# A change to a kernel

A Trainium2 kernel in Tile for eight cores. Each change is traced through the code before it is run; then its result is given, and at the end why.

## The inputs

From the reference program:

~~~python
kernel_name = 'mk_xattn_seq_d1_seqx_r4_6f484b'
~~~

The reference program's inputs, by name, type and shape, before any split over the cores:

~~~text
x: bfloat16 [16, 256, 256]
ctx_1024: bfloat16 [16, 256, 256]
L0_xattn_sa_wq: bfloat16 [256, 256]
L0_xattn_sa_bq: bfloat16 [256]
L0_xattn_sa_wk: bfloat16 [256, 256]
L0_xattn_sa_bk: bfloat16 [256]
L0_xattn_sa_wv: bfloat16 [256, 256]
L0_xattn_sa_bv: bfloat16 [256]
L0_xattn_sa_wo: bfloat16 [256, 256]
L0_xattn_sa_bo: bfloat16 [256]
L0_xattn_ca_wq: bfloat16 [256, 256]
L0_xattn_ca_bq: bfloat16 [256]
L0_xattn_ca_wk: bfloat16 [256, 256]
L0_xattn_ca_bk: bfloat16 [256]
L0_xattn_ca_wv: bfloat16 [256, 256]
L0_xattn_ca_bv: bfloat16 [256]
L0_xattn_ca_wo: bfloat16 [256, 256]
L0_xattn_ca_bo: bfloat16 [256]
L0_xattn_ln1_g: bfloat16 [256]
L0_xattn_ln1_b: bfloat16 [256]
L0_xattn_ln2_g: bfloat16 [256]
L0_xattn_ln2_b: bfloat16 [256]
L0_xattn_ln3_g: bfloat16 [256]
L0_xattn_ln3_b: bfloat16 [256]
L0_xattn_router_w: bfloat16 [256, 8]
L0_xattn_router_b: bfloat16 [8]
L0_xattn_e_w1: bfloat16 [8, 256, 1024]
L0_xattn_e_b1: bfloat16 [8, 1024]
L0_xattn_e_w2: bfloat16 [8, 1024, 256]
L0_xattn_e_b2: bfloat16 [8, 256]
~~~

## The kernel

This version passes the check below. Parts that the changes do not touch are left out, as marked.

~~~python
from concourse import bass, mybir
import concourse.tile as tile
from concourse.libnrt import PhysicalAddress, get_dma_mask_from_physical, logical_to_physical_core_id
from concourse.masks import make_identity
F32 = mybir.dt.float32
BF = mybir.dt.bfloat16
F16 = mybir.dt.float16
I32 = mybir.dt.int32
U32 = mybir.dt.uint32
ACT = mybir.ActivationFunctionType
ALU = mybir.AluOpType
AX = mybir.AxisListType
ET = mybir.EngineType
H, HD, D, FF, E = 16, 16, 256, 1024, 8
SHIFT = 20.0
def input_shard_spec():
    c = ("core_a", "core_b", "hbm")
    return {"x": (c, None, None), "ctx_1024": (c, None, None)}
def kernel(tc, ins, outs):
    nc = tc.nc
    P = 128
    NT = 4
    T = NT * P
    NS = 2 * T
    out = outs[0]
    I = lambda n: ins["L0_xattn_" + n]
    import contextlib
    with contextlib.ExitStack() as st:
        cp = st.enter_context(tc.sbuf_pool(name="const", bufs=1))
        wk = st.enter_context(tc.sbuf_pool(name="work", bufs=2))
        aps = contextlib.ExitStack()
        pa = aps.enter_context(tc.psum_pool(name="psa", bufs=2))
        ident = cp.tile([P, P], BF, name="ident")
        make_identity(nc, ident[:])
        ones = cp.tile([P, P], BF, name="ones")
        nc.vector.memset(ones[:], 1.0)
        msk = cp.tile([P, 8], F32, name="msk")
# ... lines 38 to 42 left out
        mhalf = cp.tile([P, 2], F32, name="mhalf")
        nc.vector.memset(mhalf[:], -0.5)
        shiftc = cp.tile([P, 1], F32, name="shiftc")
        nc.vector.memset(shiftc[:], -SHIFT)
        e0 = cp.tile([P, P], BF, name="e0")
        nc.vector.memset(e0[:], 0.0)
        nc.vector.memset(e0[0:1, :], 1.0)
        def load_w(name, eng):
            t = cp.tile([P, 2, D], BF, name="w_" + name)
            eng.dma_start(out=t[:], in_=I(name).rearrange("(a p) f -> p a f", p=P))
            return t
        x_sb = cp.tile([P, NT, D], BF, name="in_x")
        c_sb = cp.tile([P, NT, D], BF, name="in_c")
        xv = ins["x"].rearrange("b (i p) d -> p b i d", p=P)
        cv = ins["ctx_1024"].rearrange("b (i p) d -> p b i d", p=P)
        W = {}
        bc = {}
        def load_bc(n, eng, width=D):
            t = cp.tile([P, width], BF, name="bc_" + n)
            eng.dma_start(out=t[:], in_=I(n)[:].partition_broadcast(P))
            bc[n] = t
        cols0 = cp.tile([4, P], BF, name="cols0")
        colsA = cp.tile([12, P], BF, name="colsA")
        colsB = cp.tile([64, P], BF, name="colsB")
        def load_col(t, j, n, eng):
            eng.dma_start(out=t[2 * j:2 * j + 2, :], in_=I(n).rearrange("(a p) -> a p", p=P))
# ... lines 69 to 91 left out
        rw = cp.tile([P, 2, E], BF, name="rw")
        nc.sync.dma_start(out=rw[:], in_=I("router_w").rearrange("(a p) e -> p a e", p=P))
        b2 = cp.tile([E, D], BF, name="b2")
        nc.sync.dma_start(out=b2[:], in_=I("e_b2")[:, :])
        w1 = [cp.tile([P, 2, FF], BF, name=f"w1_{e}") for e in range(E)]
        w2 = [cp.tile([P, 8, D], BF, name=f"w2_{e}") for e in range(E)]
        st.enter_context(tc.manual_schedule(engines={ET.PE, ET.Activation, ET.DVE, ET.Pool}))
        ident16 = cp.tile([P, P], F16, name="ident16")
        nc.gpsimd.tensor_copy(ident16[:], ident[:])
        tri = cp.tile([P, P], BF, name="tri")
        nc.gpsimd.affine_select(out=tri[:], in_=ones[:], compare_op=ALU.is_gt, fill=0.0,
                                base=0, pattern=[[1, P]], channel_multiplier=-1)
        iota_s = cp.tile([P, T], F16, name="iota_s")
        nc.gpsimd.iota(iota_s[:], pattern=[[1, T]], base=1, channel_multiplier=0,
                       allow_small_or_imprecise_dtypes=True)
        iota_e = cp.tile([P, E], F32, name="iota_e")
        nc.gpsimd.iota(iota_e[:], pattern=[[1, E]], base=0, channel_multiplier=0,
                       allow_small_or_imprecise_dtypes=True)
        sid = cp.tile([P, NS // P], F32, name="sid")
        nc.gpsimd.iota(sid[:], pattern=[[P, NS // P]], base=1, channel_multiplier=1,
                       allow_small_or_imprecise_dtypes=True)
        colS = cp.tile([P, 4], F32, name="colS")
        colA = cp.tile([P, 12], F32, name="colA")
        colB = cp.tile([P, 64], F32, name="colB")
        CB = {"sa_bq": 0, "sa_bk": 2, "ca_bq": 4, "ca_bk": 6, "ln1_g": 8, "ln1_b": 10, "ln2_g": 12, "ln2_b": 14}
        def col(n, g):
            k = CB[n] + g
            return colS[:, k:k + 1] if k < 4 else colA[:, k - 4:k - 3]
        def cols_T(src, n, dst):
            ps = pa.tile([P, n], BF, name="pcol", tag="M")
            nc.tensor.transpose(ps[:], src[:], ident[:n, :n])
            nc.vector.tensor_copy(dst[:], ps[:])
        def pair_T(src, dst, b, act=False):
            ps = pa.tile([P, 2, 2, P], BF, name="tp", tag="M")
            for i in range(2):
                for a in range(2):
                    nc.tensor.transpose(ps[:, a, i, :], src[:, 2 * b + i, a * P:(a + 1) * P], ident[:])
            o = dst[:, :, b * 256:(b + 1) * 256]
            i = ps[:].rearrange("p a i t -> p a (i t)")
            if act:
                nc.scalar.copy(o, i)
            else:
                nc.vector.tensor_copy(o, i)
        def proj_T(wt, srcT, g, tsl, dst, bias, act=False):
            n = tsl.stop - tsl.start
            ps = pa.tile([P, 512], F32, name="pj", tag="M")
            for a in range(2):
                nc.tensor.matmul(ps[:, :n], lhsT=wt[:, a, g * P:(g + 1) * P], rhs=srcT[:, a, tsl],
                                 start=(a == 0), stop=(a == 1))
            if act:
                nc.scalar.activation(dst, ps[:, :n], ACT.Identity, bias=bias)
            else:
                nc.vector.tensor_scalar(out=dst, in0=ps[:, :n], scalar1=bias, scalar2=None, op0=ALU.add)
        def proj_V(wt, srcT, V, bv, b):
            ps = pa.tile([P, 2, D], F32, name="pv", tag="M")
            for i in range(2):
                for a in range(2):
                    nc.tensor.matmul(ps[:, i, :], lhsT=srcT[:, a, (2 * b + i) * P:(2 * b + i + 1) * P],
                                     rhs=wt[:, a, :], start=(a == 0), stop=(a == 1))
            nc.vector.tensor_tensor(out=V[:, 2 * b:2 * b + 2, :, 0:HD],
                                    in0=ps[:].rearrange("p i (h e) -> p i h e", h=H),
                                    in1=bv[:].rearrange("p (h e) -> p h e", h=H).unsqueeze(1).to_broadcast(
                                        [P, 2, H, HD]), op=ALU.add)
        att = contextlib.ExitStack()
        ap_ = att.enter_context(tc.sbuf_pool(name="attn", bufs=1))
        xT = ap_.tile([P, 2, T], BF, name="xT")
        cT = ap_.tile([P, 2, T], BF, name="cT")
        Qs = ap_.tile([P, 2, T], BF, name="Qs")
        Qc = ap_.tile([P, 2, T], BF, name="Qc")
        Kb = [ap_.tile([P, 2, T], BF, name=f"Kb{k}") for k in range(2)]
        Ks = ap_.tile([P, H, T], BF, name="Ks")
        Kc32 = ap_.tile([P, H, T // 2], F32, name="Kc")
        Kc = Kc32[:].bitcast(BF)
        Vs = ap_.tile([P, NT, H, HD + 1], BF, name="Vs")
        Vc = ap_.tile([P, NT, H, HD + 1], BF, name="Vc")
        x1T = ap_.tile([P, 2, T], BF, name="x1T")
        x2 = cp.tile([P, NT, D], BF, name="x2")
        x2T = cp.tile([P, 2, T], BF, name="x2T")
        nc.gpsimd.memset(Vs[:, :, :, HD:HD + 1], 1.0)
        nc.gpsimd.memset(Vc[:, :, :, HD:HD + 1], 1.0)
        nc.gpsimd.memset(Kc32[:], 0.0)
        yst32 = [cp.tile([P, 2, T // 2], F32, name=f"yst{k}") for k in range(3)]
        yst = [t[:].bitcast(BF) for t in yst32]
        def mask_K(K, kb, u):
            for h in (2 * u, 2 * u + 1):
                nc.vector.tensor_scalar(out=K[:, h, :], in0=kb[:, h // 8, :], scalar1=msk[:, h % 8:h % 8 + 1],
                                        scalar2=None, op0=ALU.mult)
        def spread_K():
            v = Kc.rearrange("p (g j) t -> p j g t", j=8)
            for j in range(8):
                r = slice(HD * j, HD * j + HD)
                nc.sync.dma_start(out=v[r, j], in_=Kb[1][r, :, :])
            load_experts()
        def load_experts():
            for e in range(E):
                nc.sync.dma_start(out=w1[e][:], in_=I("e_w1")[e].rearrange("(a p) f -> p a f", p=P))
                nc.sync.dma_start(out=w2[e][:], in_=I("e_w2")[e].rearrange("(a p) d -> p a d", p=P))
        class Post:
            def __init__(self, b, O, wo, bo, res, g, bb, dstT, tail=False, split=False):
                self.__dict__.update(b=b, O=O, wo=wo, bo=bo, res=res, g=g, bb=bb, dstT=dstT, tail=tail, split=split, ps={})
            def norm(self):
                rec = wk.tile([P, 2, H], F32, name="rec")
                nc.vector.reciprocal(rec[:], self.O[:, :, :, HD])
                self.on = wk.tile([P, 2, D], BF, name="on")
                nc.vector.tensor_tensor(out=self.on[:].rearrange("p q (h e) -> p q h e", h=H),
                                        in0=self.O[:, :, :, 0:HD],
                                        in1=rec[:].unsqueeze(3).to_broadcast([P, 2, H, HD]), op=ALU.mult)
            def tr(self):
                self.oT = wk.tile([P, 2, 2, P], BF, name="oT")
                if self.tail:
                    for q in range(2):
                        ps = pa.tile([P, 2, P], BF, name="tp", tag="S")
                        for a in range(2):
                            nc.tensor.transpose(ps[:, a, :], self.on[:, q, a * P:(a + 1) * P], ident[:])
                        (nc.vector.tensor_copy if q else nc.scalar.copy)(self.oT[:, q], ps[:])
                    return
                ps = pa.tile([P, 2, 2, P], BF, name="tp", tag="M")
                for q in range(2):
                    for a in range(2):
                        nc.tensor.transpose(ps[:, q, a, :], self.on[:, q, a * P:(a + 1) * P], ident[:])
                nc.vector.tensor_copy(self.oT[:], ps[:])
            def pre(self, q):
                if q == 0 or self.tail:
                    self.psb = pa.tile([P, 2, D], F32, name="pw", tag="M")
                self.ps[q] = self.psb[:, q, :]
                nc.tensor.matmul(self.ps[q], lhsT=e0[:], rhs=bc[self.bo][:], start=True, stop=False)
                self.res(self.ps[q], 2 * self.b + q)
            def wo_(self):
                for q in range(2):
                    if not self.tail:
                        self.pre(q)
                    for a in range(2):
                        nc.tensor.matmul(self.ps[q], lhsT=self.oT[:, q, a, :], rhs=self.wo[:, a, :],
                                         start=False, stop=(a == 1))
                self.mv = wk.tile([P, 2, 2], F32, name="mv")
                stats = wk.tile([P, 2, 6], F32, name="stats")
                self.rstd = wk.tile([P, 2], F32, name="rstd")
                for q in range(2):
                    nc.vector.bn_stats(stats[:, q, :], self.ps[q])
                for q in range(2):
                    nc.vector.bn_aggr(self.mv[:, q, :], stats[:, q, :])
                nc.vector.tensor_scalar(out=self.rstd[:], in0=self.mv[:, :, 1], scalar1=1e-5, scalar2=None,
                                        op0=ALU.add)
                nc.gpsimd.tensor_tensor(out=self.rstd[:], in0=self.rstd[:], in1=mhalf[:], op=ALU.pow)
            def z_(self):
                self.z = wk.tile([P, 2, D], BF, name="z")
                for q in range(2):
                    nc.vector.tensor_scalar(out=self.z[:, q, :], in0=self.ps[q], scalar1=self.mv[:, q, 0:1],
                                            scalar2=self.rstd[:, q:q + 1], op0=ALU.subtract, op1=ALU.mult)
            def trz(self):
                pss = [pa.tile([P, 2, P], BF, name="tz", tag="S" if self.tail else "M") for a in range(2)]
                for q in range(2):
                    for a in range(2):
                        nc.tensor.transpose(pss[a][:, q, :], self.z[:, q, a * P:(a + 1) * P], ident[:])
                for a in range(2):
                    o = self.dstT[:, a, self.b * 256:(self.b + 1) * 256]
                    i = pss[a][:].rearrange("p q t -> p (q t)")
                    if self.split and a == 0:
                        nc.scalar.activation(o, i, ACT.Identity, bias=col(self.bb, a), scale=col(self.g, a))
                    else:
                        nc.vector.tensor_scalar(out=o, in0=i, scalar1=col(self.g, a), scalar2=col(self.bb, a),
                                                op0=ALU.mult, op1=ALU.add)
        def res_sa(ps, i):
            nc.tensor.matmul(ps, lhsT=ident[:], rhs=x_sb[:, i, :], start=False, stop=False)
        def res_ca(ps, i):
            for a in range(2):
                nc.tensor.matmul(ps[:, a * P:(a + 1) * P], lhsT=x1T[:, a, i * P:(i + 1) * P], rhs=ident[:],
                                 start=False, stop=False)
        def q_ca(b, g):
            sl = slice(b * 256, b * 256 + 256)
            proj_T(W["ca_wq"], x1T, g, sl, Qc[:, g, sl], col("ca_bq", g), act=(b == 0 and g == 0))
        def warm(n):
            ps = pa.tile([P, 512], F32, name="warm", tag="S")
            for _ in range(n):
                nc.tensor.matmul(ps[:], lhsT=ident[:], rhs=w1[0][:, 0, 0:512], start=True, stop=True)
        lg = cp.tile([P, NT, E], F32, name="lg")
        mx = cp.tile([P, NT, 8], F32, name="mx")
        ix = cp.tile([P, NT, 8], U32, name="ix")
        def logits(b):
            plg = pa.tile([P, 2, E], F32, name="plg", tag="M")
            for q in range(2):
                i = 2 * b + q
                for a in range(2):
                    nc.tensor.matmul(plg[:, q, :], lhsT=x2T[:, a, i * P:(i + 1) * P], rhs=rw[:, a, :],
                                     start=(a == 0), stop=(a == 1))
            nc.vector.tensor_tensor(out=lg[:, 2 * b:2 * b + 2], in0=plg[:],
                                    in1=bc["router_b"][:].unsqueeze(1).to_broadcast([P, 2, E]), op=ALU.add)
            for q in range(2):
                nc.vector.max(mx[:, 2 * b + q, :], lg[:, 2 * b + q, :])
            for q in range(2):
                nc.vector.max_index(ix[:, 2 * b + q, :], mx[:, 2 * b + q, :], lg[:, 2 * b + q, :])
        def x2_rows(b, act=False):
            ps = pa.tile([P, 2, 2, P], BF, name="tx", tag="M")
            for q in range(2):
                i = 2 * b + q
                for a in range(2):
                    nc.tensor.transpose(ps[:, q, a, :], x2T[:, a, i * P:(i + 1) * P], ident[:])
            o = x2[:, 2 * b:2 * b + 2, :]
            i = ps[:].rearrange("p q a d -> p q (a d)")
            if act:
                nc.scalar.copy(o, i)
            else:
                nc.vector.tensor_copy(o, i)
        units = []
        for Q, K, V, causal in ((Qs, Ks, Vs, True), (Qc, Kc, Vc, False)):
            for b in range(2):
                for u in range(8):
                    units.append((Q, K, V, causal, b, u))
        NU = len(units)
        pt = {}
        Ot = {}
        def scores(n):
            Q, K, V, causal, b, u = units[n]
            S = pa.tile([P, 2, 512], F32, name="S", tag="S")
            w = 384 if causal else 512
            for j in range(2):
                h = 2 * u + j
                for kt in range(2):
                    q0 = kt * P if causal else 0
                    nq = 256 - q0
                    nc.tensor.matmul(S[:, j, kt * 256:kt * 256 + nq],
                                     lhsT=K[:, h, b * 256 + kt * P: b * 256 + kt * P + P],
                                     rhs=Q[:, h // 8, b * 256 + q0: b * 256 + 256],
                                     start=True, stop=True, skip_group_check=True)
            p = ap_.tile([P, 2, w], BF, name="p", tag="p", bufs=4)
            pt[n] = p
            nc.scalar.activation(p[:], S[:, :, 0:w], ACT.Exp, bias=shiftc[:], scale=0.25)
            if causal:
                pm = p[:].rearrange("p j (c s) -> p j c s", s=P)[:, :, 0:3:2, :]
                nc.gpsimd.affine_select(out=pm, in_=pm, compare_op=ALU.is_ge, fill=0.0, base=0,
                                        pattern=[[0, 2], [0, 2], [1, P]], channel_multiplier=-1)
        def av(n):
            Q, K, V, causal, b, u = units[n]
            if n % 8 == 0:
                Ot[n // 8] = pa.tile([P, 2, 512], F32, name="o", tag="O", bufs=1)
            O = o_view(n // 8)
            p = pt.pop(n)
            for j in range(2):
                h = 2 * u + j
                for qt in range(2):
                    kts = [0] if (causal and qt == 0) else [0, 1]
                    for kt in kts:
                        o0 = kt * 256 + (qt * P if not (causal and kt == 1) else 0)
                        nc.tensor.matmul(O[:, qt, h, :], lhsT=p[:, j, o0:o0 + P], rhs=V[:, 2 * b + kt, h, :],
                                         start=(kt == kts[0]), stop=(kt == kts[-1]))
        def o_view(k):
            return Ot[k][:, :, 0:H * (HD + 1)].rearrange("p q (h e) -> p q h e", h=H)
        full = slice(0, T)
        pair_T(x_sb, xT, 0)
        pair_T(x_sb, xT, 1, act=True)
        cols_T(cols0, 4, colS)
        proj_T(W["sa_wq"], xT, 0, full, Qs[:, 0, :], col("sa_bq", 0))
        proj_T(W["sa_wk"], xT, 0, full, Kb[0][:, 0, :], col("sa_bk", 0), act=True)
        mask_K(Ks, Kb[0], 0)
        proj_T(W["sa_wq"], xT, 1, full, Qs[:, 1, :], col("sa_bq", 1), act=True)
        scores(0)
        mask_K(Ks, Kb[0], 1)
        proj_T(W["sa_wk"], xT, 1, full, Kb[0][:, 1, :], col("sa_bk", 1), act=True)
        scores(1)
        mask_K(Ks, Kb[0], 2)
        mask_K(Ks, Kb[0], 3)
        proj_V(W["sa_wv"], xT, Vs, bc["sa_bv"], 0)
        posts = {}
        def start_post(k):
            b = k % 2
            if k < 2:
                posts[k] = Post(b, o_view(k), W["sa_wo"], "sa_bo", res_sa, "ln1_g", "ln1_b", x1T, split=(k == 0))
            else:
                posts[k] = Post(b, o_view(k), W["ca_wo"], "ca_bo", res_ca, "ln2_g", "ln2_b", x2T, tail=(k == 3), split=(k == 3))
            if k == 3:
                posts[k].pre(0)
                posts[k].pre(1)
            posts[k].norm()
        todo = {n: [] for n in range(NU + 1)}
        def at(n, f, *args, **kw):
            todo[n].append(lambda: f(*args, **kw))
        for u in range(4, 8):
            at(u - 4, mask_K, Ks, Kb[0], u)
        at(0, cols_T, colsA, 12, colA)
        at(1, pair_T, c_sb, cT, 0)
        at(2, pair_T, c_sb, cT, 1)
        at(3, proj_T, W["ca_wk"], cT, 0, full, Kb[1][:, 0, :], col("ca_bk", 0))
        at(4, proj_T, W["ca_wk"], cT, 1, full, Kb[1][:, 1, :], col("ca_bk", 1))
        at(4, spread_K)
        at(5, proj_V, W["sa_wv"], xT, Vs, bc["sa_bv"], 1)
        at(6, proj_V, W["ca_wv"], cT, Vc, bc["ca_bv"], 0)
        at(12, proj_V, W["ca_wv"], cT, Vc, bc["ca_bv"], 1)
        for k in range(3):
            at(16 + k, nc.gpsimd.memset, yst32[k][:], 0.0)
        at(20, cols_T, colsB, 64, colB)
        for k in range(3):
            n0 = 8 * k + 8
            at(n0 + 1, lambda k=k: posts[k].tr())
            at(n0 + 2, lambda k=k: posts[k].wo_())
            at(n0 + 4, lambda k=k: posts[k].z_())
            at(n0 + 5, lambda k=k: posts[k].trz())
            if k < 2:
                todo[n0 + 5] += [(lambda k=k, g=g: q_ca(k, g)) for g in range(2)]
        at(30, x2_rows, 0)
        at(31, logits, 0)
        for n in range(NU):
            if n + 2 < NU:
                scores(n + 2)
            if n >= 1:
                av(n - 1)
                if n % 8 == 0:
                    start_post(n // 8 - 1)
            for f in todo[n]:
                f()
        av(NU - 1)
        start_post(3)
        posts[3].tr()
        posts[3].wo_()
        warm(4)
        posts[3].z_()
        posts[3].trz()
        logits(1)
        x2_rows(1, act=True)
        warm(2)
        att.close()
        rt = st.enter_context(tc.sbuf_pool(name="route", bufs=1, reuse_waits="tile"))
        ixf = rt.tile([P, 2, NT], F32, name="ixf")
        nc.vector.tensor_copy(ixf[:], ix[:, :, 0:2].rearrange("p i k -> p k i"))
        M12 = rt.tile([P, 2, NT, E], BF, name="M12")
        C12 = rt.tile([P, 2, NT, E], BF, name="C12")
        ie_b = iota_e[:].unsqueeze(1).unsqueeze(1).to_broadcast([P, 2, NT, E])
        ix_b = ixf[:].unsqueeze(3).to_broadcast([P, 2, NT, E])
        nc.vector.tensor_tensor(out=M12[:], in0=ie_b, in1=ix_b, op=ALU.is_equal)
        M = rt.tile([P, NT, E], BF, name="M")
        C = rt.tile([P, NT, E], BF, name="C")
        nc.vector.tensor_tensor(out=M[:], in0=M12[:, 0], in1=M12[:, 1], op=ALU.add)
        ex = rt.tile([P, NT, 8], F32, name="ex")
        nc.gpsimd.tensor_tensor(out=ex[:], in0=mx[:], in1=mx[:, :, 0:1].to_broadcast([P, NT, 8]), op=ALU.subtract)
        nc.scalar.activation(ex[:], ex[:], ACT.Exp)
        ptot = pa.tile([P, 2, E], F32, name="ptot", tag="M")
        for i in range(NT):
            nc.tensor.matmul(ptot[:, 0, :], lhsT=ones[:], rhs=M[:, i], start=(i == 0), stop=(i == NT - 1))
        ppos = pa.tile([P, NT, E], F32, name="ppos", tag="M")
        for i in range(NT):
            for j in range(i + 1):
                nc.tensor.matmul(ppos[:, i, :], lhsT=(tri if j == i else ones)[:], rhs=M[:, j, :],
                                 start=(j == 0), stop=(j == i))
        nc.vector.tensor_tensor(out=C12[:], in0=ie_b, in1=ix_b, op=ALU.is_gt)
        toti = rt.tile([1, 2, E], I32, name="toti")
        nc.vector.tensor_scalar(out=toti[:, 0, :], in0=ptot[0:1, 0, :], scalar1=1.0, scalar2=float(T),
                                op0=ALU.max, op1=ALU.min)
        nc.vector.tensor_tensor(out=C[:], in0=C12[:, 0], in1=C12[:, 1], op=ALU.add)
        sme = rt.tile([P, NT], F32, name="sme")
        dp = rt.tile([P, NT], F32, name="dp")
        nc.vector.tensor_reduce(out=sme[:], in_=ex[:], axis=AX.X, op=ALU.add)
        nc.vector.tensor_tensor(out=dp[:], in0=ex[:, :, 1], in1=ex[:, :, 0], op=ALU.subtract)
        p1 = rt.tile([P, NT, E], F32, name="p1")
        nc.vector.scalar_tensor_tensor(out=p1[:], in0=ppos[:], scalar=1.0, in1=M[:],
                                       op0=ALU.add, op1=ALU.mult)
        nc.vector.reciprocal(sme[:], sme[:])
        nc.vector.tensor_tensor(out=dp[:], in0=dp[:], in1=sme[:], op=ALU.mult)
        nc.scalar.activation(dp[:], dp[:], ACT.Exp)
        poff = pa.tile([P, E], F32, name="poff", tag="M")
        for i in range(NT):
            nc.tensor.matmul(poff[:], lhsT=ones[:], rhs=C[:, i], start=(i == 0), stop=(i == NT - 1))
        warm(3)
        tot = rt.tile([P, E], F32, name="tot")
        offi = toti[:, 1, :]
        why = "counts and offsets are clamped on the vector engine before the load"
        def regs(eng, row):
            _, vals = nc.values_load_multi_w_load_instructions(
                toti[0:1, row, :], engines=[eng], min_val=0 if row else 1, max_val=NS if row else T,
                skip_runtime_bounds_check_because=why)
            return vals
# ... lines 461 to 464 left out
        def shape_regs(e):
            r = nc.tensor.shape_register(e)
            nc.tensor.move_shape([r], [[(1, cnt_pe[e])]])
            a = nc.scalar.shape_register(e)
            nc.scalar.move_shape([a], [[(1, cnt_act[e])]])
            v = nc.vector.shape_register(e)
            nc.vector.move_shape([v], [[(1, cnt_dve[e])]])
            shp[e] = (r, a, v)
        NST = NS // P
        yT = rt.tile([P, 2, NS + T], BF, name="yT")
        sel, pd, xg, hT, py = {}, {}, {}, {}, {}
        def open_pp():
            aps.close()
            return st.enter_context(tc.psum_pool(name="psm", bufs=2, reuse_waits="tile"))
        def make_sel(e):
            v = shp[e][2]
            sel[e] = wk.tile([P, NT, T], BF, name="sel", tag="sel", bufs=2)
            for i in range(NT):
                nc.vector.tensor_scalar(out=sel[e][:, i, :].shape_from_register(v),
                                        in0=iota_s[:].shape_from_register(v),
                                        scalar1=p1[:, i, e:e + 1], scalar2=None, op0=ALU.is_equal)
        def disp_mm(e, a, i):
            r = shp[e][0]
            if i == 0:
                pd[e, a] = pp.tile([P, 512], F32, name=f"pd{a}", tag=f"D{a}", bufs=1)
            nc.tensor.matmul(pd[e, a][:].shape_from_register(r), lhsT=x2[:, i, a * P:(a + 1) * P],
                             rhs=sel[e][:, i, :].shape_from_register(r), start=(i == 0), stop=(i == NT - 1))
        def disp_cp(e, a):
            v = shp[e][2]
            xg[e, a] = wk.tile([P, T], BF, name=f"xg{a}", tag=f"xg{a}", bufs=2)
            nc.vector.tensor_copy(xg[e, a][:].shape_from_register(v), pd[e, a][:].shape_from_register(v))
        def l1(e, ft):
            r, a_, _ = shp[e]
            if ft == 0:
                hT[e] = wk.tile([P, 8, T], BF, name="hT", tag="hT", bufs=2)
            ps = pp.tile([P, 512], F32, name="ph", tag="M", bufs=4)
            for a in range(2):
                nc.tensor.matmul(ps[:, :].shape_from_register(r), lhsT=w1[e][:, a, ft * P:(ft + 1) * P],
                                 rhs=xg[e, a][:].shape_from_register(r), start=(a == 0), stop=(a == 1))
            nc.scalar.activation(hT[e][:, ft, :].shape_from_register(a_), ps[:, :].shape_from_register(a_),
                                 ACT.Gelu, bias=colB[:, e * 8 + ft:e * 8 + ft + 1])
        def l2(e, ft):
            r = shp[e][0]
            if ft == 0:
                py[e] = pp.tile([P, 2, 512], F32, name="py", tag="S", bufs=1)
            for a in range(2):
                nc.tensor.matmul(py[e][:, a, :].shape_from_register(r), lhsT=w2[e][:, ft, a * P:(a + 1) * P],
                                 rhs=hT[e][:, ft, :].shape_from_register(r), start=(ft == 0), stop=(ft == 7))
        def y_out(e):
            a_ = shp[e][1]
            for a in range(2):
                nc.scalar.activation(yst[e % 3][:, a, :].shape_from_register(a_),
                                     py[e][:, a, :].shape_from_register(a_), ACT.Copy)
        def y_place(e):
            nc.vector.tensor_copy(yT[:, :, bass.ds(off_last if e == E - 1 else off_dve[e], T)], yst[e % 3])
        Comb = rt.tile([P, NST, T], BF, name="Comb")
        def comb_parts(s, eng):
            c0 = wk.tile([P, 2, T], BF, name="c0", tag="c0" if eng is nc.vector else "c1")
            yield eng.tensor_scalar(out=c0[:], in0=srow[:], scalar1=sid[:, s:s + 1], scalar2=None, op0=ALU.is_equal)
            yield eng.tensor_tensor(out=c0[:], in0=c0[:], in1=wrow[:], op=ALU.mult)
            yield eng.tensor_tensor(out=Comb[:, s, :], in0=c0[:, 0], in1=c0[:, 1], op=ALU.add)
        def row(src, idn, dst, k):
            ps = pp.tile([P, 512], F32, name="prow", tag="M", bufs=4)
            for i in range(NT):
                nc.tensor.matmul(ps[:, i * P:(i + 1) * P], lhsT=src[:, k, i:i + 1].to_broadcast([P, P]),
                                 rhs=idn[:], start=True, stop=True)
            nc.vector.tensor_copy(dst[:, k, :], ps[:])
# ... lines 532 to 550 left out
        wts = rt.tile([P, 2, NT], F32, name="wts")
        wd2 = rt.tile([P, 2, NT, E], F32, name="wd2")
        wd = rt.tile([P, NT, E], BF, name="wd")
        sm = rt.tile([P, 2, NT, E], F32, name="sm")
        slot = rt.tile([P, 2, NT], F32, name="slot")
        wts16 = rt.tile([P, 2, NT], BF, name="wts16")
        slot16 = rt.tile([P, 2, NT], F16, name="slot16")
        srow = rt.tile([P, 2, T], F16, name="srow")
        wrow = rt.tile([P, 2, T], BF, name="wrow")
        wdT = rt.tile([E, NT, P], BF, name="wdT")
        p2 = rt.tile([P, NT, E], F32, name="p2")
        def prep():
            nc.vector.tensor_scalar(out=wts[:, 0], in0=dp[:], scalar1=1.0, scalar2=None, op0=ALU.add)
            nc.vector.reciprocal(wts[:, 0], wts[:, 0])
            nc.vector.tensor_tensor(out=wts[:, 1], in0=dp[:], in1=wts[:, 0], op=ALU.mult)
            nc.vector.tensor_copy(wts16[:], wts[:])
            nc.gpsimd.tensor_tensor(out=p2[:], in0=p1[:], in1=tot[:].unsqueeze(1).to_broadcast([P, NT, E]),
                                    op=ALU.add)
            nc.gpsimd.tensor_tensor(out=sm[:], in0=M12[:], in1=p2[:].unsqueeze(1).to_broadcast([P, 2, NT, E]),
                                    op=ALU.mult)
            nc.gpsimd.tensor_tensor(out=wd2[:], in0=M12[:], in1=wts[:].unsqueeze(3).to_broadcast([P, 2, NT, E]),
                                    op=ALU.mult)
            nc.gpsimd.tensor_tensor(out=wd[:], in0=wd2[:, 0], in1=wd2[:, 1], op=ALU.add)
        def prep2():
            nc.vector.tensor_reduce(out=slot[:], in_=sm[:], axis=AX.X, op=ALU.add)
            nc.vector.tensor_copy(slot16[:], slot[:])
        def prep_wd():
            pwt = pp.tile([E, NT, P], BF, name="pwt", tag="M", bufs=4)
            for i in range(NT):
                nc.tensor.transpose(pwt[:, i, :], wd[:, i, :], ident[:])
            nc.vector.tensor_copy(wdT[:], pwt[:])
        ysb = rt.tile([P, NST, D], BF, name="ysb")
        pc = {}
        def y_rows(s):
            ps = pp.tile([P, 2, P], BF, name="pyt", tag=f"D{s % 2}", bufs=1)
            for a in range(2):
                nc.tensor.transpose(ps[:, a, :], yT[:, a, s * P:(s + 1) * P], ident[:])
            psv = ps[:].rearrange("p a d -> p (a d)")
            if s % 2:
                nc.vector.tensor_copy(ysb[:, s, :], psv)
            else:
                nc.scalar.copy(ysb[:, s, :], psv)
        def combine_head(i):
            pc[i] = pp.tile([P, 512], F32, name="pc", tag="M", bufs=4)[:, :D]
            nc.tensor.matmul(pc[i], lhsT=ident[:], rhs=x2[:, i, :], start=True, stop=False)
            nc.tensor.matmul(pc[i], lhsT=wdT[:, i, :], rhs=b2[:], start=False, stop=False)
        def combine(i, tiles):
            for s in tiles:
                nc.tensor.matmul(pc[i], lhsT=Comb[:, s, i * P:(i + 1) * P], rhs=ysb[:, s, :],
                                 start=False, stop=(s == NST - 1))
# ... lines 601 to 652 left out
        mine = [rt.tile([P, D], BF, name=f"mine{i}") for i in range(NT)]
        every = [rt.tile([P, 8, D], BF, name=f"every{i}") for i in range(NT)]
# ... lines 655 to 658 left out
                def phys(r):
                    return logical_to_physical_core_id(arm.logical - rank + r, arm.node_id_4, trn_type="TRN2")
# ... lines 661 to 671 left out
        with tc.collective(replica_groups=[list(range(8))], shared_outs=[t[:] for t in every], sems=NT) as cc:
            mv3, rs3, tmp3 = {}, {}, {}
            for i in range(NT + 1):
                k = i - 1
                if i < NT:
                    ps = pc[i]
                    combine(i, range(half, NST))
                    st3 = wk.tile([P, 6], F32, name="st3")
                    nc.vector.bn_stats(st3[:], ps)
                    mv3[i] = wk.tile([P, 2], F32, name="mv3")
                    rs3[i] = wk.tile([P, 1], F32, name="rs3")
                    tmp3[i] = wk.tile([P, D], F32, name="tmp3")
# ... lines 684 to 696 left out
~~~

## The check

Each version is built for the chip and then run in the instruction-level simulator with its race detector on. The run must end, and the outputs must be finite and agree with the reference within bounds. A version can fail by a data race, a semaphore race, a deadlock, NaN or inf, wrong values, a read of memory that it has not written, or a refusal by the build. The simulator fills memory that was never written with NaN and refuses most reads of bytes that still belong to an earlier tile. Tile gives a tile its slot at its first write; tiles of one tag take their slots in the order in which the code first writes them, while other ready work may be reordered; a deadlock over slots is found when the kernel is built. The race detector takes semaphore waits and drains, with what follows from them, as order. Queue order serves between TensorE's matmuls and transposes, except in the row-tile case below; on another engine it does not order a compute instruction's write after an earlier compute instruction's read, whatever the distance. It also counts as data races, when nothing orders them, two engines on one PSUM bank and 32-partition quadrant, reads included; two matmuls from different row tiles of one tiling mode into one bank and quadrant; and two Pool instructions in which different Q7 cores both read or both write the same 16 partitions, the cores being counted from each operand's start partition. A wait on an engine's compute instruction covers its earlier compute instructions. Most reads of SBUF or PSUM bytes last written under another tensor's name are refused, padding included.

## Change 1, to the kernel above

~~~diff
--- before.py
+++ after.py
@@ -172,10 +172,9 @@
         nc.gpsimd.memset(Kc32[:], 0.0)
         yst32 = [cp.tile([P, 2, T // 2], F32, name=f"yst{k}") for k in range(3)]
         yst = [t[:].bitcast(BF) for t in yst32]
-        def mask_K(K, kb, u):
-            for h in (2 * u, 2 * u + 1):
-                nc.vector.tensor_scalar(out=K[:, h, :], in0=kb[:, h // 8, :], scalar1=msk[:, h % 8:h % 8 + 1],
-                                        scalar2=None, op0=ALU.mult)
+        def mask_K(K, kb, h):
+            nc.vector.tensor_scalar(out=K[:, h, :], in0=kb[:, h // 8, :], scalar1=msk[:, h % 8:h % 8 + 1],
+                                    scalar2=None, op0=ALU.mult)
         def spread_K():
             v = Kc.rearrange("p (g j) t -> p j g t", j=8)
             for j in range(8):
@@ -187,69 +186,57 @@
                 nc.sync.dma_start(out=w1[e][:], in_=I("e_w1")[e].rearrange("(a p) f -> p a f", p=P))
                 nc.sync.dma_start(out=w2[e][:], in_=I("e_w2")[e].rearrange("(a p) d -> p a d", p=P))
         class Post:
-            def __init__(self, b, O, wo, bo, res, g, bb, dstT, tail=False, split=False):
-                self.__dict__.update(b=b, O=O, wo=wo, bo=bo, res=res, g=g, bb=bb, dstT=dstT, tail=tail, split=split, ps={})
-            def norm(self):
-                rec = wk.tile([P, 2, H], F32, name="rec")
-                nc.vector.reciprocal(rec[:], self.O[:, :, :, HD])
-                self.on = wk.tile([P, 2, D], BF, name="on")
-                nc.vector.tensor_tensor(out=self.on[:].rearrange("p q (h e) -> p q h e", h=H),
-                                        in0=self.O[:, :, :, 0:HD],
-                                        in1=rec[:].unsqueeze(3).to_broadcast([P, 2, H, HD]), op=ALU.mult)
+            def __init__(self, i, O, wo, bo, res, g, bb, dstT, tail):
+                self.__dict__.update(i=i, O=O, wo=wo, bo=bo, res=res, g=g, bb=bb, dstT=dstT, tail=tail)
+                if tail:
+                    self.pre()
+                rec = wk.tile([P, H], F32, name="rec")
+                nc.vector.reciprocal(rec[:], O[:, :, HD])
+                self.on = wk.tile([P, D], BF, name="on")
+                nc.vector.tensor_tensor(out=self.on[:].rearrange("p (h e) -> p h e", h=H), in0=O[:, :, 0:HD],
+                                        in1=rec[:].unsqueeze(2).to_broadcast([P, H, HD]), op=ALU.mult)
             def tr(self):
-                self.oT = wk.tile([P, 2, 2, P], BF, name="oT")
+                self.oT = wk.tile([P, 2, P], BF, name="oT")
+                ps = pa.tile([P, 2, P], BF, name="tp", tag="S" if self.tail else "M")
+                for a in range(2):
+                    nc.tensor.transpose(ps[:, a, :], self.on[:, a * P:(a + 1) * P], ident[:])
+                nc.vector.tensor_copy(self.oT[:], ps[:])
+            def pre(self):
+                self.ps = pa.tile([P, D], F32, name="pw", tag="M")[:]
+                nc.tensor.matmul(self.ps, lhsT=e0[:], rhs=bc[self.bo][:], start=True, stop=False)
+                self.res(self.ps, self.i)
+            def wo_(self):
+                if not self.tail:
+                    self.pre()
+                for a in range(2):
+                    nc.tensor.matmul(self.ps, lhsT=self.oT[:, a, :], rhs=self.wo[:, a, :],
+                                     start=False, stop=(a == 1))
+                self.mv = wk.tile([P, 2], F32, name="mv")
+                stats = wk.tile([P, 6], F32, name="stats")
+                self.rstd = wk.tile([P, 1], F32, name="rstd")
+                nc.vector.bn_stats(stats[:], self.ps)
+                nc.vector.bn_aggr(self.mv[:], stats[:])
+                nc.vector.tensor_scalar(out=self.rstd[:], in0=self.mv[:, 1:2], scalar1=1e-5, scalar2=None,
+                                        op0=ALU.add)
+                nc.gpsimd.tensor_tensor(out=self.rstd[:], in0=self.rstd[:], in1=mhalf[:, 0:1], op=ALU.pow)
+            def z_(self):
+                self.z = wk.tile([P, D], BF, name="z")
+                nc.vector.tensor_scalar(out=self.z[:], in0=self.ps, scalar1=self.mv[:, 0:1],
+                                        scalar2=self.rstd[:], op0=ALU.subtract, op1=ALU.mult)
+            def trz(self):
                 if self.tail:
-                    for q in range(2):
-                        ps = pa.tile([P, 2, P], BF, name="tp", tag="S")
-                        for a in range(2):
-                            nc.tensor.transpose(ps[:, a, :], self.on[:, q, a * P:(a + 1) * P], ident[:])
-                        (nc.vector.tensor_copy if q else nc.scalar.copy)(self.oT[:, q], ps[:])
-                    return
-                ps = pa.tile([P, 2, 2, P], BF, name="tp", tag="M")
-                for q in range(2):
-                    for a in range(2):
-                        nc.tensor.transpose(ps[:, q, a, :], self.on[:, q, a * P:(a + 1) * P], ident[:])
-                nc.vector.tensor_copy(self.oT[:], ps[:])
-            def pre(self, q):
-                if q == 0 or self.tail:
-                    self.psb = pa.tile([P, 2, D], F32, name="pw", tag="M")
-                self.ps[q] = self.psb[:, q, :]
-                nc.tensor.matmul(self.ps[q], lhsT=e0[:], rhs=bc[self.bo][:], start=True, stop=False)
-                self.res(self.ps[q], 2 * self.b + q)
-            def wo_(self):
-                for q in range(2):
-                    if not self.tail:
-                        self.pre(q)
-                    for a in range(2):
-                        nc.tensor.matmul(self.ps[q], lhsT=self.oT[:, q, a, :], rhs=self.wo[:, a, :],
-                                         start=False, stop=(a == 1))
-                self.mv = wk.tile([P, 2, 2], F32, name="mv")
-                stats = wk.tile([P, 2, 6], F32, name="stats")
-                self.rstd = wk.tile([P, 2], F32, name="rstd")
-                for q in range(2):
-                    nc.vector.bn_stats(stats[:, q, :], self.ps[q])
-                for q in range(2):
-                    nc.vector.bn_aggr(self.mv[:, q, :], stats[:, q, :])
-                nc.vector.tensor_scalar(out=self.rstd[:], in0=self.mv[:, :, 1], scalar1=1e-5, scalar2=None,
-                                        op0=ALU.add)
-                nc.gpsimd.tensor_tensor(out=self.rstd[:], in0=self.rstd[:], in1=mhalf[:], op=ALU.pow)
-            def z_(self):
-                self.z = wk.tile([P, 2, D], BF, name="z")
-                for q in range(2):
-                    nc.vector.tensor_scalar(out=self.z[:, q, :], in0=self.ps[q], scalar1=self.mv[:, q, 0:1],
-                                            scalar2=self.rstd[:, q:q + 1], op0=ALU.subtract, op1=ALU.mult)
-            def trz(self):
-                pss = [pa.tile([P, 2, P], BF, name="tz", tag="S" if self.tail else "M") for a in range(2)]
-                for q in range(2):
-                    for a in range(2):
-                        nc.tensor.transpose(pss[a][:, q, :], self.z[:, q, a * P:(a + 1) * P], ident[:])
+                    pss = [pa.tile([P, P], BF, name="tz", tag="S")[:] for a in range(2)]
+                else:
+                    t = pa.tile([P, 2, P], BF, name="tz", tag="M")
+                    pss = [t[:, a, :] for a in range(2)]
                 for a in range(2):
-                    o = self.dstT[:, a, self.b * 256:(self.b + 1) * 256]
-                    i = pss[a][:].rearrange("p q t -> p (q t)")
-                    if self.split and a == 0:
-                        nc.scalar.activation(o, i, ACT.Identity, bias=col(self.bb, a), scale=col(self.g, a))
+                    nc.tensor.transpose(pss[a], self.z[:, a * P:(a + 1) * P], ident[:])
+                for a in range(2):
+                    o = self.dstT[:, a, self.i * P:(self.i + 1) * P]
+                    if self.tail and a == 0:
+                        nc.scalar.activation(o, pss[a], ACT.Identity, bias=col(self.bb, a), scale=col(self.g, a))
                     else:
-                        nc.vector.tensor_scalar(out=o, in0=i, scalar1=col(self.g, a), scalar2=col(self.bb, a),
+                        nc.vector.tensor_scalar(out=o, in0=pss[a], scalar1=col(self.g, a), scalar2=col(self.bb, a),
                                                 op0=ALU.mult, op1=ALU.add)
         def res_sa(ps, i):
             nc.tensor.matmul(ps, lhsT=ident[:], rhs=x_sb[:, i, :], start=False, stop=False)
@@ -257,9 +244,15 @@
             for a in range(2):
                 nc.tensor.matmul(ps[:, a * P:(a + 1) * P], lhsT=x1T[:, a, i * P:(i + 1) * P], rhs=ident[:],
                                  start=False, stop=False)
-        def q_ca(b, g):
-            sl = slice(b * 256, b * 256 + 256)
-            proj_T(W["ca_wq"], x1T, g, sl, Qc[:, g, sl], col("ca_bq", g), act=(b == 0 and g == 0))
+        def q_ca(i):
+            ps = pa.tile([P, 2, P], F32, name="pq", tag="M")
+            for g in range(2):
+                for a in range(2):
+                    nc.tensor.matmul(ps[:, g, :], lhsT=W["ca_wq"][:, a, g * P:(g + 1) * P],
+                                     rhs=x1T[:, a, i * P:(i + 1) * P], start=(a == 0), stop=(a == 1))
+            for g in range(2):
+                nc.vector.tensor_scalar(out=Qc[:, g, i * P:(i + 1) * P], in0=ps[:, g, :],
+                                        scalar1=col("ca_bq", g), scalar2=None, op0=ALU.add)
         def warm(n):
             ps = pa.tile([P, 512], F32, name="warm", tag="S")
             for _ in range(n):
@@ -267,146 +260,131 @@
         lg = cp.tile([P, NT, E], F32, name="lg")
         mx = cp.tile([P, NT, 8], F32, name="mx")
         ix = cp.tile([P, NT, 8], U32, name="ix")
-        def logits(b):
-            plg = pa.tile([P, 2, E], F32, name="plg", tag="M")
-            for q in range(2):
-                i = 2 * b + q
-                for a in range(2):
-                    nc.tensor.matmul(plg[:, q, :], lhsT=x2T[:, a, i * P:(i + 1) * P], rhs=rw[:, a, :],
-                                     start=(a == 0), stop=(a == 1))
-            nc.vector.tensor_tensor(out=lg[:, 2 * b:2 * b + 2], in0=plg[:],
-                                    in1=bc["router_b"][:].unsqueeze(1).to_broadcast([P, 2, E]), op=ALU.add)
-            for q in range(2):
-                nc.vector.max(mx[:, 2 * b + q, :], lg[:, 2 * b + q, :])
-            for q in range(2):
-                nc.vector.max_index(ix[:, 2 * b + q, :], mx[:, 2 * b + q, :], lg[:, 2 * b + q, :])
-        def x2_rows(b, act=False):
-            ps = pa.tile([P, 2, 2, P], BF, name="tx", tag="M")
-            for q in range(2):
-                i = 2 * b + q
-                for a in range(2):
-                    nc.tensor.transpose(ps[:, q, a, :], x2T[:, a, i * P:(i + 1) * P], ident[:])
-            o = x2[:, 2 * b:2 * b + 2, :]
-            i = ps[:].rearrange("p q a d -> p q (a d)")
+        def logits(i):
+            plg = pa.tile([P, E], F32, name="plg", tag="M")
+            for a in range(2):
+                nc.tensor.matmul(plg[:], lhsT=x2T[:, a, i * P:(i + 1) * P], rhs=rw[:, a, :],
+                                 start=(a == 0), stop=(a == 1))
+            nc.vector.tensor_tensor(out=lg[:, i], in0=plg[:], in1=bc["router_b"][:], op=ALU.add)
+            nc.vector.max(mx[:, i, :], lg[:, i, :])
+            nc.vector.max_index(ix[:, i, :], mx[:, i, :], lg[:, i, :])
+        def x2_rows(i, act=False):
+            ps = pa.tile([P, 2, P], BF, name="tx", tag="M")
+            for a in range(2):
+                nc.tensor.transpose(ps[:, a, :], x2T[:, a, i * P:(i + 1) * P], ident[:])
+            src = ps[:].rearrange("p a d -> p (a d)")
             if act:
-                nc.scalar.copy(o, i)
+                nc.scalar.copy(x2[:, i, :], src)
             else:
-                nc.vector.tensor_copy(o, i)
+                nc.vector.tensor_copy(x2[:, i, :], src)
+        ORDER = (1, 3, 0, 2)
         units = []
         for Q, K, V, causal in ((Qs, Ks, Vs, True), (Qc, Kc, Vc, False)):
-            for b in range(2):
-                for u in range(8):
-                    units.append((Q, K, V, causal, b, u))
+            for i in ORDER:
+                kts = (0,) if causal and i % 2 == 0 else (0, 1)
+                nh = 8 // len(kts)
+                for u in range(H // nh):
+                    units.append((Q, K, V, causal, i, kts, range(u * nh, u * nh + nh)))
         NU = len(units)
-        pt = {}
-        Ot = {}
+        pt, Ot = {}, {}
         def scores(n):
-            Q, K, V, causal, b, u = units[n]
-            S = pa.tile([P, 2, 512], F32, name="S", tag="S")
-            w = 384 if causal else 512
-            for j in range(2):
-                h = 2 * u + j
-                for kt in range(2):
-                    q0 = kt * P if causal else 0
-                    nq = 256 - q0
-                    nc.tensor.matmul(S[:, j, kt * 256:kt * 256 + nq],
-                                     lhsT=K[:, h, b * 256 + kt * P: b * 256 + kt * P + P],
-                                     rhs=Q[:, h // 8, b * 256 + q0: b * 256 + 256],
+            Q, K, V, causal, i, kts, heads = units[n]
+            S = pa.tile([P, 1024], F32, name="S", tag="S")
+            c = 0
+            for h in heads:
+                for kt in kts:
+                    k0 = (i // 2) * 256 + kt * P
+                    nc.tensor.matmul(S[:, c:c + P], lhsT=K[:, h, k0:k0 + P],
+                                     rhs=Q[:, h // 8, i * P:(i + 1) * P],
                                      start=True, stop=True, skip_group_check=True)
-            p = ap_.tile([P, 2, w], BF, name="p", tag="p", bufs=4)
+                    c += P
+            p = ap_.tile([P, len(heads), len(kts), P], BF, name="p", tag="p", bufs=4)
             pt[n] = p
-            nc.scalar.activation(p[:], S[:, :, 0:w], ACT.Exp, bias=shiftc[:], scale=0.25)
+            nc.scalar.activation(p[:].rearrange("p h k q -> p (h k q)"), S[:], ACT.Exp, bias=shiftc[:], scale=0.25)
             if causal:
-                pm = p[:].rearrange("p j (c s) -> p j c s", s=P)[:, :, 0:3:2, :]
+                pm = p[:, :, len(kts) - 1, :]
                 nc.gpsimd.affine_select(out=pm, in_=pm, compare_op=ALU.is_ge, fill=0.0, base=0,
-                                        pattern=[[0, 2], [0, 2], [1, P]], channel_multiplier=-1)
+                                        pattern=[[0, len(heads)], [1, P]], channel_multiplier=-1)
         def av(n):
-            Q, K, V, causal, b, u = units[n]
-            if n % 8 == 0:
-                Ot[n // 8] = pa.tile([P, 2, 512], F32, name="o", tag="O", bufs=1)
-            O = o_view(n // 8)
+            Q, K, V, causal, i, kts, heads = units[n]
+            if heads[0] == 0:
+                Ot[causal, i] = pa.tile([P, H * (HD + 1)], F32, name="o", tag="O")
+            O = Ot[causal, i][:].rearrange("p (h e) -> p h e", h=H)
             p = pt.pop(n)
-            for j in range(2):
-                h = 2 * u + j
-                for qt in range(2):
-                    kts = [0] if (causal and qt == 0) else [0, 1]
-                    for kt in kts:
-                        o0 = kt * 256 + (qt * P if not (causal and kt == 1) else 0)
-                        nc.tensor.matmul(O[:, qt, h, :], lhsT=p[:, j, o0:o0 + P], rhs=V[:, 2 * b + kt, h, :],
-                                         start=(kt == kts[0]), stop=(kt == kts[-1]))
-        def o_view(k):
-            return Ot[k][:, :, 0:H * (HD + 1)].rearrange("p q (h e) -> p q h e", h=H)
+            for j, h in enumerate(heads):
+                for kt in kts:
+                    nc.tensor.matmul(O[:, h, :], lhsT=p[:, j, kt, :], rhs=V[:, 2 * (i // 2) + kt, h, :],
+                                     start=(kt == 0), stop=(kt == kts[-1]))
+            return O if heads[-1] == H - 1 else None
+        def make_post(causal, i, O, tail=False):
+            if causal:
+                return Post(i, O, W["sa_wo"], "sa_bo", res_sa, "ln1_g", "ln1_b", x1T, tail)
+            return Post(i, O, W["ca_wo"], "ca_bo", res_ca, "ln2_g", "ln2_b", x2T, tail)
+        def mask_heads(lo, hi):
+            for h in range(lo, hi):
+                mask_K(Ks, Kb[0], h)
         full = slice(0, T)
         pair_T(x_sb, xT, 0)
         pair_T(x_sb, xT, 1, act=True)
         cols_T(cols0, 4, colS)
         proj_T(W["sa_wq"], xT, 0, full, Qs[:, 0, :], col("sa_bq", 0))
         proj_T(W["sa_wk"], xT, 0, full, Kb[0][:, 0, :], col("sa_bk", 0), act=True)
-        mask_K(Ks, Kb[0], 0)
+        mask_heads(0, 4)
         proj_T(W["sa_wq"], xT, 1, full, Qs[:, 1, :], col("sa_bq", 1), act=True)
         scores(0)
-        mask_K(Ks, Kb[0], 1)
+        mask_heads(4, 8)
         proj_T(W["sa_wk"], xT, 1, full, Kb[0][:, 1, :], col("sa_bk", 1), act=True)
         scores(1)
-        mask_K(Ks, Kb[0], 2)
-        mask_K(Ks, Kb[0], 3)
+        mask_heads(8, 12)
         proj_V(W["sa_wv"], xT, Vs, bc["sa_bv"], 0)
-        posts = {}
-        def start_post(k):
-            b = k % 2
-            if k < 2:
-                posts[k] = Post(b, o_view(k), W["sa_wo"], "sa_bo", res_sa, "ln1_g", "ln1_b", x1T, split=(k == 0))
-            else:
-                posts[k] = Post(b, o_view(k), W["ca_wo"], "ca_bo", res_ca, "ln2_g", "ln2_b", x2T, tail=(k == 3), split=(k == 3))
-            if k == 3:
-                posts[k].pre(0)
-                posts[k].pre(1)
-            posts[k].norm()
-        todo = {n: [] for n in range(NU + 1)}
+        todo = {n: [] for n in range(NU + 8)}
         def at(n, f, *args, **kw):
             todo[n].append(lambda: f(*args, **kw))
-        for u in range(4, 8):
-            at(u - 4, mask_K, Ks, Kb[0], u)
+        at(0, mask_heads, 12, 16)
         at(0, cols_T, colsA, 12, colA)
-        at(1, pair_T, c_sb, cT, 0)
+        at(1, proj_V, W["sa_wv"], xT, Vs, bc["sa_bv"], 1)
+        at(2, pair_T, c_sb, cT, 0)
         at(2, pair_T, c_sb, cT, 1)
         at(3, proj_T, W["ca_wk"], cT, 0, full, Kb[1][:, 0, :], col("ca_bk", 0))
-        at(4, proj_T, W["ca_wk"], cT, 1, full, Kb[1][:, 1, :], col("ca_bk", 1))
-        at(4, spread_K)
-        at(5, proj_V, W["sa_wv"], xT, Vs, bc["sa_bv"], 1)
-        at(6, proj_V, W["ca_wv"], cT, Vc, bc["ca_bv"], 0)
-        at(12, proj_V, W["ca_wv"], cT, Vc, bc["ca_bv"], 1)
+        at(3, proj_T, W["ca_wk"], cT, 1, full, Kb[1][:, 1, :], col("ca_bk", 1))
+        at(3, spread_K)
+        at(9, proj_V, W["ca_wv"], cT, Vc, bc["ca_bv"], 0)
+        at(11, proj_V, W["ca_wv"], cT, Vc, bc["ca_bv"], 1)
         for k in range(3):
-            at(16 + k, nc.gpsimd.memset, yst32[k][:], 0.0)
+            at(13 + k, nc.gpsimd.memset, yst32[k][:], 0.0)
         at(20, cols_T, colsB, 64, colB)
-        for k in range(3):
-            n0 = 8 * k + 8
-            at(n0 + 1, lambda k=k: posts[k].tr())
-            at(n0 + 2, lambda k=k: posts[k].wo_())
-            at(n0 + 4, lambda k=k: posts[k].z_())
-            at(n0 + 5, lambda k=k: posts[k].trz())
-            if k < 2:
-                todo[n0 + 5] += [(lambda k=k, g=g: q_ca(k, g)) for g in range(2)]
-        at(30, x2_rows, 0)
-        at(31, logits, 0)
+        def schedule_post(n, causal, i, O):
+            post = make_post(causal, i, O)
+            at(n + 1, post.tr)
+            at(n + 2, post.wo_)
+            at(n + 3, post.z_)
+            at(n + 4, post.trz)
+            if causal:
+                at(n + 5, q_ca, i)
+            else:
+                at(n + 6, logits, i)
+                at(n + 6, x2_rows, i)
         for n in range(NU):
             if n + 2 < NU:
                 scores(n + 2)
             if n >= 1:
-                av(n - 1)
-                if n % 8 == 0:
-                    start_post(n // 8 - 1)
+                O = av(n - 1)
+                if O is not None:
+                    schedule_post(n, units[n - 1][3], units[n - 1][4], O)
             for f in todo[n]:
                 f()
-        av(NU - 1)
-        start_post(3)
-        posts[3].tr()
-        posts[3].wo_()
-        warm(4)
-        posts[3].z_()
-        posts[3].trz()
-        logits(1)
-        x2_rows(1, act=True)
+        O = av(NU - 1)
+        last = make_post(False, ORDER[-1], O, tail=True)
+        for n in range(NU, NU + 8):
+            for f in todo[n]:
+                f()
+        last.tr()
+        last.wo_()
+        warm(3)
+        last.z_()
+        last.trz()
+        logits(ORDER[-1])
+        x2_rows(ORDER[-1], act=True)
         warm(2)
         att.close()
         rt = st.enter_context(tc.sbuf_pool(name="route", bufs=1, reuse_waits="tile"))
~~~

### Trace

1. Hunks in order.
   - `mask_K(K, kb, h)` now handles one head per call.
   - `Post` works on one 128-row tile `i`. Its `wk` tiles shrink, `pw`, `tp` and `tz` keep tags M or S, and the tail calls `pre()` in the constructor.
   - `q_ca(i)` uses one `pq` tile of tag M for both g, with DVE evacuation.
   - `logits(i)` and `x2_rows(i)` take one tile each, tag M.
   - `ORDER` and `units` are rebuilt. `scores` fills a flat `S` [P,1024], `p` becomes 4-D, and the affine mask is rewritten.
   - `av` uses `o` [P,272] in tag O with the pool default bufs=2.
   - The driver has new `todo` indices, and leftovers are flushed after the last `make_post`.

2. Are the units complete? For causal i=1 and i=3, kts=(0,1), nh=4, giving 4 units each. For i=0 and i=2, kts=(0,), nh=8, giving 2 each: 12 units. Cross units have nh=4, so 4×4=16. NU=28. Cross units 12–15 serve i=1, 16–19 i=3, 20–23 i=0 and 24–27 i=2. `range(u * nh, u * nh + nh)` covers heads 0..15 each time.

3. Is the mask right? Query tile i lies in sample i//2, and keys start at `(i // 2) * 256 + kt * P`. For odd i, kt=0 is wholly earlier and kt=1 is the diagonal. For even i, kt=0 is the diagonal. `pm = p[:, :, len(kts) - 1, :]` picks the diagonal, with shape [P,4,128] or [P,8,128]. Its pattern `[[0, len(heads)], [1, P]]` matches, and the value q−k ≥ 0 keeps causal entries. For even i, kt=1 would be wholly masked and is left out. The arithmetic holds.

4. PSUM space and rules. M: 1 bank × 2. S: 4096 bytes, 2 banks × 2. O: 272×4=1088 bytes, padded to one bank, × 2. The sum is 2+4+2=8 banks. In `scores`, c runs 0,128,…,896; each matmul is 128 columns and none crosses column 512, so each stays in one bank. The Exp reads 1024 contiguous fp32 into `p`, whose three dims also multiply to 1024.

5. Can groups sharing the O bank spoil one another? The Trainium skill's PSUM page says a first matmul clears the written-bits of the whole bank and keeps the data. Per head the order is kt=0 with start, then kt=1 with stop, before the next head begins. No group is open when another starts, so finished sums survive. `pq` does the same per g. `pw` starts over all 256 columns with `e0`, and the two half-width `res_ca` matmuls then add to set bits.

6. First trips: are K, Q and V written before they are read?
   - `scores(0)` needs heads 0–3: `mask_heads(0, 4)` comes before it.
   - `scores(1)` needs 4–7: masked. `scores(2)` at n=0 needs 8–11: `mask_heads(8, 12)`, and `Qs[:, 1]` is projected earlier.
   - `scores(3)` at n=1 needs 12–15: masked in `todo[0]`.
   - `av(0)` reads Vs tiles 0,1, projected before the loop. `av(4)` at n=5 reads tiles 2,3, projected at 1.

7. Is Qc written before the cross scores? Post i=1 is created at n=4 after av(3): tr 5, wo 6, z 7, trz 8, `q_ca` 9; `scores(12)` runs at n=10. Post i=3 is created at 8, `q_ca` at 13, `scores(16)` at 14. Post i=0 is created at 10, `q_ca` at 15, `scores(20)` at 18. Post i=2 is created at 12, `q_ca` at 17, `scores(24)` at 22. The tightest gap is one trip, and the todo of trip n precedes the scores of n+1. Kc comes from `spread_K` at 3, ahead of n=10. Vc is at 9 and 11, ahead of av(12) at n=13 and av(16) at n=17.

8. Do the cross posts reach every row? Created at n=16 (i=1), 20 (i=3) and 24 (i=0); `logits` and `x2_rows` fall at 22, 26 and 30. Trip 30 is past NU−1=27, but `for n in range(NU, NU + 8)` runs 28..35 and `todo` has 36 lists. The last, i=2, is handled directly. So lg, mx, ix and x2 are written for 1, 3, 0, 2.

9. Slots of M inside the loop: `pw` is held from wo to z.
   - Post 1: 6 to 7, nothing between.
   - Post 3: wo 10; `todo[11]` first has the static `proj_V`, then z. One tile between.
   - Post 0: wo 12, and in `todo[13]` `q_ca(3)` precedes z. One tile.
   - Post 2: wo 14, then `q_ca(0)`, then z at 15. One tile.
   - In trips 22 and 26, `logits` and `x2_rows` were appended earlier and come before wo.
   The second slot serves each.

10. Slots of M in the tail: does the early `pre()` block the flush? `last` takes one M slot, which is released only after `last.z_`. Then `trz` of i=0 (`tz`), `logits(0)` (`plg`) and `x2_rows(0)` (`tx`) each need an M slot. Three tiles lie between. If slots were rotated strictly, `plg` would need the slot of `pw` and the in-order PE would stop. The allocator takes slots from a free pool, so `tz`, `plg` and `tx` reuse the one other slot, each freed by DVE readers that depend on nothing from `last.z_`. The wait for those readers is acyclic. It closes on free-pool allocation, with some remaining doubt.

11. S slots in the tail: `tp` (read by the `oT` copy), `warm` (no reader), then two `tz` held together. There are two slots and earlier ones release. In the tail, ACT reads `pss[0]` and DVE `pss[1]`; these are separate S tiles, so separate banks. In the non-tail form one M tile is read by DVE alone.

12. Operand checks. `rstd` is [P,1] F32 in SBUF, and Pool's pow uses `mhalf[:, 0:1]`, SBUF as well. `mv[:, 0:1]` and `rstd[:]` are F32 pointer scalars. DVE's norm takes PSUM `O` and SBUF `rec`, one PSUM input. `pow` stays on Pool, and no Pool instruction touches PSUM. Transposes write even, unit-step bf16 runs.

13. SBUF tags: `rec`, `on`, `oT`, `mv`, `stats`, `z` are smaller than before, bufs=2. At most two posts overlap: post 0's `z` at 13 is read at 14, and post 2's `z` is written at 15. `p` keeps 2048 bytes with bufs=4, and only about three are live. No space check is needed.

14. Late moves: `colA` at 0 serves `ln1` and `ca_bq` from 3 on. The `yst32` memsets at 13–15 and `colsB` at 20 precede their uses after `att.close()`. `o_view` and `start_post` have no printed use left.

15. Weighing: dataflow, mask, accumulation and bank counts close. The riskiest new access is the `plg` write while `last`'s `pw` holds a slot; it is closed by the free-pool slot taken after the DVE read of `tz`. The forecast is a pass, with a slot deadlock as the main alternative.

Verdict before the run: it passes the check (chance of passing: 77 in 100).

### Result

The version passed the check.

## Why change 1 passed

A near version read memory that it had not written, or went out of bounds:

~~~text
concourse.bass_interp.WorkerFailure: Worker process crashed during simulation: 1 (exit code 1), 2 (exit code 1), 3 (exit code 1), 4 (exit code 1), 5 (exit code 1), 6 (exit code 1), 7 (exit code 1), 8 (exit code 1)
Worker 1 raised RuntimeError: Attempt to read data for sbuf tensor Qc_210 (id: 61) accessed memory that's uninitialized
(The other workers' errors are in this exception's `raised`, and on stderr.)
~~~

From that version to this one:

~~~diff
--- before.py
+++ after.py
@@ -358,8 +358,8 @@
             at(n + 1, post.tr)
             at(n + 2, post.wo_)
-            at(n + 4, post.z_)
-            at(n + 5, post.trz)
+            at(n + 3, post.z_)
+            at(n + 4, post.trz)
             if causal:
-                at(n + 6, q_ca, i)
+                at(n + 5, q_ca, i)
             else:
                 at(n + 6, logits, i)
~~~

The place that could most easily break is the order in which Qc is written and read. The loop calls `scores(n + 2)` at the top of trip n and runs `todo[n]` at its end, and Tile takes dependencies from the traced order. A score matmul traced ahead of `q_ca` therefore has no earlier write to wait for. The traced order comes from the code, and the message agrees with it.

Post i=1 is created at n=4, after `av(3)`. With `at(n + 5, q_ca, i)` it writes Qc in trip 9, and `scores(12)` reads it at the top of trip 10. For i=3 the write is in trip 13 and `scores(16)` reads in trip 14. Each write is queued in the trip just before its read, with no trip to spare. For i=0 and i=2 the writes come in trips 15 and 17, and the first reads in trips 18 and 22.

The near version had `at(n + 6, q_ca, i)`, with `z_` and `trz` also a trip later. There `q_ca(1)` lands in `todo[10]`, behind `scores(12)` in the same trip, and `q_ca(3)` in `todo[14]`, behind `scores(16)`. Its message, that reading `Qc_210` "accessed memory that's uninitialized", names the tensor. The first failing read is likely `scores(12)`. Moving the three calls one trip earlier restores the order.

On a chip. No chip run of this version is shown, and a pass in the simulator leaves that open.

The trace in hindsight. Step 7 decided it: `q_ca` at 9 against `scores(12)` at 10, and 13 against 14.

Step 13 is false twice. "only about three are live": trip n issues `scores(n + 2)` before `av(n - 1)`, so p of n-1, n, n+1 and n+2 are live, four, exactly `bufs=4`. "At most two posts overlap": post 2 is built at the top of trip 12, before post 3's `trz` in `todo[12]`, with post 0 also open, so three. Per tag, two buffers still serve.

Step 14 misplaces two uses: the read of `colA` in trip 3 is of `ca_bk`, while `ln1` is first read in trip 8 and `ca_bq` in trip 9. The write in trip 0 still comes first.

Step 10 left a doubt about slot choice; the pass settles that this build finds no deadlock with `pw` held over `tz`, `plg` and `tx`.

To carry over. When a software-pipelined loop is re-indexed, compare for each deferred producer the trip and the place within the trip with the first prefetched read. A write queued at the end of the trip whose start reads it comes too late.
